# Audio encoder layer with sparse attention, tanh attention and routed experts

A Trainium2 kernel in raw Bass, and a series of changes to it. Each change is traced through the code, then its result is given.

The kernel runs in stages: `norms_and_ranks`, `sequences`, `tanh_attention`, `route` and `experts`, over NB = 16 sequences of 750 tokens that are halved to S = 375. In a stage each engine has its own queue of steps. In the stages that loop, `rounds` or a local `run` gives most steps a lead, so that in round r a step handles sequence (in `experts`, block) r + lead, with a prologue, a hardware loop of `body` rounds and a tail. Inside a stage, engines are ordered by semaphores, most with counts that grow with the sequence or block index, and by the order of steps on each queue. In `tanh_attention` some buffers exist four times (`z`, `rows`, `h_in`), some twice (`ex`, `zT`), and others once (`pT`, `uT`, `rs[k]`, the PSUM tensors).

## The inputs

The reference program's inputs, by name, type and shape:

~~~text
x: float32 [16, 750, 128]
L0_tok_q_w: float32 [128, 128]
L0_tok_q_b: float32 [128]
L0_tok_k_w: float32 [128, 128]
L0_tok_k_b: float32 [128]
L0_tok_v_w: float32 [128, 128]
L0_tok_v_b: float32 [128]
L0_tok_o_w: float32 [128, 128]
L0_tok_o_b: float32 [128]
L0_tok_ln1_g: float32 [128]
L0_tok_ln1_b: float32 [128]
L0_tok_f1_w: float32 [128, 512]
L0_tok_f1_b: float32 [512]
L0_tok_f2_w: float32 [512, 128]
L0_tok_f2_b: float32 [128]
L0_tok_ln2_g: float32 [128]
L0_tok_ln2_b: float32 [128]
L0_tok_conv_w: float32 [128, 128, 3]
L0_tok_conv_b: float32 [128]
L0_attn_attention_weights: float32 [128, 128]
L0_ffn_Wr: float32 [128, 8]
L0_ffn_br: float32 [8]
L0_ffn_W1: float32 [8, 128, 512]
L0_ffn_b1: float32 [8, 512]
L0_ffn_W2: float32 [8, 512, 128]
L0_ffn_b2: float32 [8, 128]
~~~

## The kernel

This version passes the check below. Parts that the changes do not touch are left out, as marked.

~~~python
from contextlib import ExitStack
import concourse.bass as bass
from concourse import mybir
import numpy as np
F32 = mybir.dt.float32
BF16 = mybir.dt.bfloat16
I32 = mybir.dt.int32
ALU = mybir.AluOpType
ACT = mybir.ActivationFunctionType
AX = mybir.AxisListType
NB, L, D = 16, 750, 128
H = 8
HD = D // H
SCALE = float(HD) ** -0.5
K_TOP = max(1, int(L * 0.2))
EPS = 1e-5
FF = 512
TT = 125
NT = L // TT
HALF = L // 2
NG = NB * H
JT = 76
NJ = 2 * JT
PARTS = 6
KR = PARTS * HD
S = L // 2
ST = S // TT
NTILE = NB * ST
E = 8
EH = 512
BLK = 128
ROUNDER = 1.5 * 2.0 ** 23
CUTS = 4
NBLK = (NB * S) // BLK + E
assert NT * TT == L and ST * TT == S and K_TOP + 2 == NJ and NG == 128
COLS = ["o_b", "ln1_g", "ln1_b", "f2_b", "ln2_g", "ln2_b", "conv_b", "f1_b0", "f1_b1", "f1_b2", "f1_b3"]
def rounds(eng, steps, count, body, first):
    def round_of(r, i=0):
        for lead, step in steps:
            b = r + lead
            if not isinstance(i, int) or 0 <= b < count:
                step(body * i + b, b % body, i + b // body)
    leads = [lead for lead, _ in steps]
    loops = (count - max(leads) - first) // body
    for r in range(-max(leads), first):
        round_of(r)
    with eng.Fori(0, loops) as i:
        for r in range(first, first + body):
            round_of(r, i)
    for r in range(first + body * loops, count - min(leads)):
        round_of(r)
def wait_before(eng, semaphore, count):
    if not isinstance(count, int) or count > 0:
        eng.wait_ge(semaphore, count)
def stage3_tensors(sb):
    return {
# ... lines 57 to 75 left out
    }
def stage3_loads(c, io):
    rows = {n: io[n].rearrange("(a n) -> a n", a=1).to_broadcast([TT, D]) for n in ("L0_tok_k_b", "L0_tok_v_b")}
    return [(c["wkv"][:, 0:D], io["L0_tok_k_w"]), (c["wkv"][:, D:2 * D], io["L0_tok_v_w"]),
# ... lines 80 to 84 left out
def norms_and_ranks(nc, t, io):
    BUFS = 4
    with ExitStack() as ctx:
        def sb(name, shape, dt=F32):
            return ctx.enter_context(nc.sbuf_tensor(name, shape, dt))
        def sem(name):
            return ctx.enter_context(nc.semaphore(name))
# ... lines 92 to 102 left out
        rank = sb("rank", [NG, L])
        rank_bf = sb("rank_bf", [NG, L], BF16)
        xT_ps = [ctx.enter_context(nc.psum_tensor(f"xT_ps{p}", [D, 2, 512], F32)) for p in range(2)]
        q_ps = [ctx.enter_context(nc.psum_tensor(f"q_ps{p}", [D, 2, 512], F32)) for p in range(2)]
        w_loaded = sem("w_loaded")
        const_loaded = sem("const_loaded")
        const_set = sem("const_set")
        x_loaded = [sem(f"x_loaded1{p}") for p in range(BUFS)]
        xT_done = sem("xT_done1")
        xT_ready = sem("xT_ready1")
        q_done = sem("q_done")
        q_ready = sem("q_ready")
        q_stored = [sem(f"q_stored{p}") for p in range(BUFS)]
# ... lines 116 to 123 left out
        with nc.Block() as block:
            @block.sync
            def _(sp):
                sp.dma_start(t["ident"][:, :], io["c_ident"]).then_inc(w_loaded, 16)
                sp.dma_start(wq[:, :], io["L0_tok_q_w"]).then_inc(w_loaded, 16)
                sp.dma_start(qb[:, :], io["L0_tok_q_b"].rearrange("(a n) -> a n", a=1).to_broadcast([TT, D])).then_inc(w_loaded, 16)
                def load(b, p, j):
                    wait_before(sp, xT_done, b - BUFS + 1)
                    sp.dma_start(x_in[p][:, :, :], x_v[bass.ds(b, 1), :, :, :].rearrange("b p n d -> (b p) n d")).then_inc(x_loaded[p], 16)
                rounds(sp, [(3, load)], NB, BUFS, 2)
                loads = stage3_loads(t["stage3"], io)
                for dst, src in loads:
                    sp.dma_start(dst, src).then_inc(const_loaded, 16)
                sp.wait_ge(const_loaded, 16 * len(loads))
                sp.wait_ge(ranks_ready, 1)
                sp.dma_start(io["rank_rows"], rank_bf[:, :]).then_inc(ranks_out, 16)
                sp.wait_ge(ranks_out, 16)
            @block.gpsimd
            def _(pool):
                c = t["stage3"]
                done = [0]
                def chain(ins):
                    done[0] += 1
                    ins.then_inc(const_set, 1)
                    pool.wait_ge(const_set, done[0])
                chain(pool.memset(c["mean"][:, :], 1.0 / D))
                chain(pool.memset(c["eps"][:, :], EPS))
                chain(pool.memset(c["v_pad"][:, :, :, :], 0.0))
                for odd in range(2):
                    chain(pool.memset(c["v_pad"][:, :, odd:H:2, HD * (1 - odd):HD * (1 - odd) + 1], 1.0))
                chain(pool.memset(c["kT"][KR:KR + 3, :, :], -1.0))
                chain(pool.memset(c["fu"][:, :], 0.0))
                for k in range(3):
                    chain(pool.memset(c["attp"][:, k, :], 0.0))
                chain(pool.memset(c["att"][:, :], 0.0))
                pool.wait_ge(const_loaded, 16 * len(stage3_loads(c, io)))
                chain(pool.tensor_copy(c["iota_bf"][:, :], c["iota"][:, :]))
                pool.wait_ge(w_loaded, 48)
                chain(pool.tensor_copy(c["ident_bf"][:, :], t["ident"][:, :]))
            @block.tensor
            def _(pe):
                pe.wait_ge(w_loaded, 48)
                def turn_x(b, p, j):
                    pe.wait_ge(x_loaded[p], 16 * j + 16)
                    for n in range(NT):
                        mm = pe.transpose(xT_ps[p % 2][:, n // 3, (n % 3) * TT:(n % 3 + 1) * TT],
                                          x_in[p][:, n, :], t["ident"][0:TT, 0:TT])
                    mm.then_inc(xT_done, 1)
                def project(b, p, j):
                    pe.wait_ge(xT_ready, b + 1)
                    wait_before(pe, q_ready, b - 1)
                    for n in range(NT):
                        mm = pe.matmul(q_ps[p % 2][0:TT, n // 3, (n % 3) * D:(n % 3 + 1) * D],
                                       xT[p % 2][:, n * TT:(n + 1) * TT], wq[:, :], start=True, stop=True)
                    mm.then_inc(q_done, 1)
                rounds(pe, [(1, turn_x), (0, project)], NB, BUFS, 2)
                pe.wait_ge(norm_ready, NB)
                for n in range(NT):
                    mm = pe.transpose(xT_ps[0][:, n // 3, (n % 3) * TT:(n % 3 + 1) * TT], qn_tok[:, n, :],
                                      t["ident"][0:TT, 0:TT])
                mm.then_inc(norms_turned, 1)
                pe.wait_ge(ranks_ready, 1)
                for n in range(NT):
                    mm = pe.transpose(q_ps[0][0:TT, n // 3, (n % 3) * NG:(n % 3 + 1) * NG], rank[:, n * TT:(n + 1) * TT],
                                      t["ident"][:, :])
                mm.then_inc(ranks_turned, 1)
            @block.scalar
            def _(act):
                act.preload_act_table_set("natural_log_exp_and_others")
                for p in range(BUFS):
                    act.sem_inc(q_stored[p], 16)
                def take_xT(b, p, j):
                    act.wait_ge(xT_done, b + 1)
                    act.activation(xT[p % 2][:, :].rearrange("p (a c) -> p a c", a=2), xT_ps[p % 2][:, :, 0:HALF],
                                   ACT.Copy).then_inc(xT_ready, 1)
                def square(b, p, j):
                    act.wait_ge(q_ready, b + 1)
                    wait_before(act, norm_ready, b - 1)
                    act.activation(sq[p % 2][:, :], q_sb[p][:, :], ACT.Square).then_inc(sq_ready, 1)
                    act.dma_start(io["q_rows"][bass.ds(b, 1), :, :].rearrange("b p n -> (b p) n"), q_sb[p][:, :]).then_inc(q_stored[p], 16)
                rounds(act, [(1, take_xT), (0, square)], NB, BUFS, 2)
                for p in range(BUFS):
                    act.wait_ge(q_stored[p], 16 * (NB // BUFS) + 16)
            @block.vector
            def _(dve):
                step = [0]
                def chain(ins):
                    step[0] += 1
                    ins.then_inc(top, 1)
                    dve.wait_ge(top, step[0])
                chain(dve.memset(ones[:, :], 1.0))
# ... lines 215 to 245 left out
def sequences(nc, t, io):
    P_TILES = ["xT", "k", "v"]
    A_ONLY = [f"kt{i}" for i in range(4)] + ["g0", "g1"] + [f"max{i}" for i in range(2 * H)] + ["mt"] + [f"s{h}" for h in range(H)]
    E_TILES = ["c2", "m2", "cv", "ht"]
    D_ONLY = ["sc", "o", "c1", "m1", "f0", "f1", "f2", "f3", "ff"]
    A_TILES = [step for part, step in order() if step in P_TILES + A_ONLY]
    D_TILES = [step for part, step in order() if step in E_TILES + D_ONLY]
    A_SLOTS = 2
    FIRST_A, FIRST_D = A_TILES.index("xT"), D_TILES.index("sc")
    EMPTY = [("P", name) for name in A_TILES[FIRST_A:] if name not in P_TILES] + [("ADE", "xT"), ("ADE", "k")] \
# ... lines 256 to 258 left out
    A_PER = len(A_TILES) // A_SLOTS
    D_PER = len(D_TILES)
# ... lines 261 to 264 left out
    with ExitStack() as ctx:
        def sb(name, shape, dt=F32):
            return ctx.enter_context(nc.sbuf_tensor(name, shape, dt))
        def sem(name):
            return ctx.enter_context(nc.semaphore(name))
# ... lines 270 to 280 left out
        G = sb("G", [TT, NT, H, NJ], BF16)
        GT = sb("GT", [JT, 2, H * L], BF16)
# ... lines 283 to 306 left out
        a_ps = [ctx.enter_context(nc.psum_tensor(f"a_ps{s}", [128, 2, 512], F32)) for s in range(A_SLOTS)]
        d_ps = ctx.enter_context(nc.psum_tensor("d_ps", [128, 2, 512], F32))
        pv_ps = ctx.enter_context(nc.psum_tensor("pv_ps", [128, 512], F32))
        at_ps = ctx.enter_context(nc.psum_tensor("at_ps", [128, 512], F32))
# ... lines 311 to 344 left out
        def a_slot(name):
            return A_TILES.index(name) % A_SLOTS
        def a_count(name, b):
            return A_PER * (b if name in P_TILES else b + 1) + A_TILES.index(name) // A_SLOTS + 1
# ... lines 349 to 352 left out
        def d_count(name, b):
            return D_PER * (b + 1 if name in E_TILES else b) + D_TILES.index(name) + 1
        def await_a(eng, what, name, b):
            wait_before(eng, what[a_slot(name)], a_count(name, b))
        def col(name):
            return cols[:, COLS.index(name):COLS.index(name) + 1]
        def gate(eng):
            eng.sem_inc(gates[eng], 1)
        def two(ap):
# ... lines 362 to 364 left out
        KTS = TT + 1
# ... lines 366 to 368 left out
        def run(eng, part_p, part_a, part_d, part_e, hand_on=None):
            SHARE = {"P": (part_p, 1), "A": (part_a, 0), "D": (part_d, -1), "E": (part_e, -2)}
            def round_of(b, pb, parts="PADE"):
                for part, step in ORDER:
                    steps, lead = SHARE[part]
                    if hand_on and (parts, step) in EMPTY:
                        hand_on(step, b + lead)
                    if part in parts and step in steps:
                        steps[step](b + lead, (pb + lead) % 2)
            round_of(-1, 1, "P")
            round_of(0, 0, "PA")
            round_of(1, 1, "PAD")
            with eng.Fori(0, NB // 2 - 2) as i:
                round_of(2 * i + 2, 0)
                round_of(2 * i + 3, 1)
            round_of(NB - 2, 0)
            round_of(NB - 1, 1, "ADE")
            round_of(NB, 0, "DE")
            round_of(NB + 1, 1, "E")
        ORDER = order()
        with nc.Block() as block:
            @block.sync
            def _(sp):
                sp.sem_inc(h_stored, 16)
                def load(b, pb):
                    await_a(sp, a_done, "xT", b - 1)
                    gate(sp)
# ... lines 396 to 417 left out
            def _(pool):
                def take_off(x, n, out, whole, part):
                    def go(b, pb):
                        pool.wait_ge(rounded[x], 2 * b + n)
                        pool.tensor_tensor(out, whole, part, ALU.subtract).then_inc(reduced[x], 1)
                    return go
                def copy_q(b, pb):
                    pool.wait_ge(rounded["q"], 2 * b + 2)
                    gate(pool)
                    for src, to in Q_COPIES:
                        ins = pool.tensor_copy(qst[:, :, to, :], qst[:, :, src, :])
                    ins.then_inc(copied["q"], 1)
                def residual_bias(b, pb):
                    pool.wait_ge(d_free, d_count("o", b))
                    gate(pool)
                    pool.tensor_scalar(aob[:, :], ao[:, :], col("ln2_b"), None, ALU.add).then_inc(aob_ready, 1)
                run(pool, {"q_rest": take_off("q", 1, q_rest[:, :, :], q_in[:, :, :], qst[:, :, 0, :]),
                           "q_third": take_off("q", 2, qst[:, :, 5, :], q_rest[:, :, :], qst[:, :, 3, :]),
                           "q_copy": copy_q,
                           "k_rest": take_off("k", 1, k_rest[:, :, :], kf[:, :, :], kst[:, :, 0, :]),
                           "k_third": take_off("k", 2, kst[:, :, 2, :], k_rest[:, :, :], kst[:, :, 1, :])},
                    {}, {"o": residual_bias}, {})
# ... lines 440 to 621 left out
            def _(act):
# ... lines 623 to 648 left out
                def round_part(x, n, out, whole, last_read):
                    def go(b, pb):
# ... lines 651 to 653 left out
                        else:
                            act.wait_ge(reduced[x], 2 * b + 1)
                        act.activation(out, whole, ACT.Copy).then_inc(rounded[x], 1)
                    return go
                def x_there(b):
                    return {"q": lambda: act.wait_ge(q_loaded, 16 * b + 16), "k": lambda: await_a(act, a_free, "k", b)}
                def take_pv(b, pb):
                    act.wait_ge(pv_done[0], b + 1)
                    act.wait_ge(pv_done[1], b + 1)
                    act.activation(au[:, :, :].rearrange("p a c -> p (a c)"), pv_ps[:, 0:2 * NJ], ACT.Copy).then_inc(au_ready, 1)
                def take_sc(b, pb):
                    act.wait_ge(d_done, d_count("sc", b))
                    act.activation(two(attT[:, :]), d_ps[:, :, 0:HALF], ACT.Copy).then_inc(d_free, 1)
                def take_o(b, pb):
                    act.wait_ge(d_done, d_count("o", b))
# ... lines 669 to 677 left out
                def take_m(i):
                    def go(b, pb):
                        act.wait_ge(d_done, d_count(f"m{i}", b))
                        act.activation(two(sq[:, :]), d_ps[:, :, 0:HALF], ACT.Ln, bias=eps[:, :]).then_inc(d_free, 1)
                        act.wait_ge(d_free, d_count(f"m{i}", b))
                        act.activation(sq[:, :], sq[:, :], ACT.Exp, scale=-0.5).then_inc(rstd_ready, 1)
# ... lines 684 to 692 left out
                def take_h(b, pb):
                    act.wait_ge(d_done, d_count("ht", b))
                    act.wait_ge(h_stored, 16 * b + 16)
                    act.activation(h_sb[:, :], d_ps[0:TT, 0, 0:ST * D], ACT.Copy).then_inc(h_ready, 1)
                    act.wait_ge(h_ready, b + 1)
                    act.sem_inc(d_free, 1)
# ... lines 699 to 721 left out
            def _(dve):
                def one_hots(part):
                    def go(b, pb):
# ... lines 725 to 730 left out
                        if part == NT - 1:
                            ins.then_inc(g_ready, 1)
                    return go
                def slot_rows(b, pb):
                    dve.wait_ge(rank_loaded, 16 * b + 16)
                    wait_before(dve, d_done, d_count("sc", b - 1))
                    for jt in range(2):
                        ins = dve.tensor_scalar(GT[:, jt, :], rank_bc[:, :], slot_id[:, jt:jt + 1], None, ALU.is_equal)
                    ins.then_inc(gt_ready, 1)
                def take_k(b, pb):
                    await_a(dve, a_done, "k", b)
# ... lines 742 to 745 left out
                def take_v(b, pb):
                    await_a(dve, a_done, "v", b)
                    wait_before(dve, pv_done[1], b)
                    for a in range(2):
                        for odd in range(2):
                            ins = dve.tensor_tensor(
# ... lines 752 to 754 left out
                                .to_broadcast([TT, 3, H // 2, HD]), ALU.add)
                    ins.then_inc(a_free[a_slot("v")], 1)
                def take_kT(i):
                    def go(b, pb):
# ... lines 759 to 783 left out
                def take_att(b, pb):
# ... lines 785 to 787 left out
                    for odd in range(2):
                        dve.reciprocal(rden[:, :, odd:4:2], at[:, :, odd:4:2, HD * (1 - odd)]).then_inc(att_step, 1)
                    dve.wait_ge(att_step, 7 * b + 2)
                    for odd in range(2):
# ... lines 792 to 795 left out
                    dve.wait_ge(att_step, 7 * b + 4)
                    dve.tensor_copy(attp[:, 0, :], att[:, :]).then_inc(att_step, 1)
                    dve.wait_ge(att_step, 7 * b + 5)
                    dve.tensor_tensor(att_rest[:, :], att[:, :], attp[:, 0, :], ALU.subtract).then_inc(att_step, 1)
                    dve.wait_ge(att_step, 7 * b + 6)
                    dve.tensor_copy(attp[:, 1, :], att_rest[:, :]).then_inc(att_step, 1)
                    dve.wait_ge(att_step, 7 * b + 7)
                    dve.tensor_tensor(attp[:, 2, :], att_rest[:, :], attp[:, 1, :], ALU.subtract).then_inc(attp_ready, 1)
                def copy_k(b, pb):
                    dve.wait_ge(rounded["k"], 2 * b + 2)
                    for src, to in K_COPIES:
                        ins = dve.tensor_copy(kst[:, :, to, :], kst[:, :, src, :])
                    ins.then_inc(copied["k"], 1)
                def residual1(b, pb):
                    dve.wait_ge(d_free, d_count("o", b))
# ... lines 811 to 864 left out
ACT_KT = ()
ACT_F = (0, 1, 2, 3)
K_COPIES = ((0, 3), (0, 5), (1, 4))
Q_COPIES = ((0, 1), (0, 2), (3, 4))
# ... lines 869 to 876 left out
def tanh_attention(nc, t, io):
    BUFS = 4
    with ExitStack() as ctx:
        def sb(name, shape, dt=F32):
            return ctx.enter_context(nc.sbuf_tensor(name, shape, dt))
        def sem(name):
            return ctx.enter_context(nc.semaphore(name))
# ... lines 884 to 889 left out
        rows = [sb(f"rows{p}", [TT, ST, 2 * D]) for p in range(BUFS)]
        zero_row = sb("zero_row", [1, 2 * D])
        stats = [sb(f"ln_stats{k}", [TT, ST, 6]) for k in range(2)]
        mv = [sb(f"ln_mv{k}", [TT, ST, 2]) for k in range(2)]
        ve = [sb(f"ln_ve{k}", [TT, ST]) for k in range(2)]
        rs = [sb(f"ln_rs{k}", [TT, ST]) for k in range(2)]
        zT = [sb(f"zT{p}", [D, S]) for p in range(2)]
        pT = sb("pT", [D, S])
        th = sb("tanh_s", [TT, ST, S])
        ex = [sb(f"exp_s{p}", [TT, ST, S]) for p in range(2)]
        rden = sb("rden4", [TT, ST])
        uT = sb("uT4", [D, S])
        zT_ps = ctx.enter_context(nc.psum_tensor("zT_ps", [128, 512], F32))
        pT_ps = ctx.enter_context(nc.psum_tensor("pT_ps", [128, 512], F32))
        s_ps = ctx.enter_context(nc.psum_tensor("s_ps", [128, ST, 512], F32))
        o_ps = ctx.enter_context(nc.psum_tensor("o_ps4", [128, 512], F32))
        uT_ps = ctx.enter_context(nc.psum_tensor("uT_ps", [128, 512], F32))
        l_ps = ctx.enter_context(nc.psum_tensor("l_ps", [128, 512], F32))
# ... lines 908 to 917 left out
        n_ready = [sem(f"n_ready4{k}") for k in range(2)]
        rows_stored = [sem(f"rows_stored{p}") for p in range(BUFS)]
        zero_made = sem("zero_made")
        logits = t["logits"]
        rows_v = io["token_rows"][1:1 + NB * S, :].rearrange("(b n p) d -> b p n d", n=ST, p=TT)
        def run(eng, steps):
            rounds(eng, steps, NB, BUFS, 2)
        with nc.Block() as block:
            @block.sync
            def _(sp):
                sp.dma_start(aw[:, :], io["L0_attn_attention_weights"]).then_inc(w4, 16)
                sp.dma_start(wr[:, :], io["L0_ffn_Wr"]).then_inc(w4, 16)
                sp.dma_start(brc[:, :], io["L0_ffn_br"].rearrange("(a n) -> a n", a=1).to_broadcast([TT, E])).then_inc(w4, 16)
                def load(b, p, j):
                    wait_before(sp, hh_ready, ST * (b - BUFS + 1))
                    sp.dma_start(h_in[p][:, :, :].rearrange("p n d -> p (n d)"),
                                 io["h_rows"][bass.ds(b, 1), :, :].rearrange("b p n -> (b p) n")).then_inc(h_loaded[p], 16)
                def store(b, p, j):
                    sp.wait_ge(n_ready[1], b + 1)
                    sp.dma_start(rows_v[bass.ds(b, 1), :, :, :].rearrange("b p n d -> (b p) n d"), rows[p][:, :, :]).then_inc(rows_stored[p], 16)
                def load_expert(b, p, j):
                    assert BUFS == 4 and NB == 2 * E
                    e = 2 * j + p // 2
                    if p % 2 == 0:
                        pieces = [(t["w1"][:, bass.ds(e, 1), :].rearrange("d e h -> d (e h)"),
                                   io["L0_ffn_W1"][bass.ds(e, 1), :, :].rearrange("e d h -> (e d) h")),
                                  (t["b1"][:, bass.ds(e * EH, EH)], io["L0_ffn_b1"][bass.ds(e, 1), :].to_broadcast([128, EH]))]
                    else:
                        pieces = [(t["w2"][:, bass.ds(e * (EH // 128), EH // 128), :],
                                   io["L0_ffn_W2"][bass.ds(e, 1), :, :].rearrange("e (c p) d -> p (e c) d", p=128)),
                                  (t["b2"][:, bass.ds(e * D, D)], io["L0_ffn_b2"][bass.ds(e, 1), :].to_broadcast([128, D]))]
                    for dst, src in pieces:
                        sp.dma_start(dst, src).then_inc(t["experts_loaded"], 16)
                sp.wait_ge(zero_made, 1)
                sp.dma_start(io["token_rows"][0:1, :], zero_row[:, :]).then_inc(zero_made, 16)
                for p in range(BUFS):
                    sp.sem_inc(rows_stored[p], 16)
                run(sp, [(4, load), (0, load_expert), (-1, store)])
                sp.wait_ge(zero_made, 17)
                for p in range(BUFS):
                    sp.wait_ge(rows_stored[p], 16 * (NB // BUFS) + 16)
            @block.gpsimd
            def _(pool):
                pool.memset(zero_row[:, :], 0.0).then_inc(zero_made, 1)
                pool.memset(minus_half[:, :], -0.5).then_inc(set4, 1)
                pool.wait_ge(set4, 1)
                def power(k):
                    def go(b, p, j):
                        pool.wait_ge(ve_ready[k], b + 1)
                        pool.tensor_tensor(rs[k][:, :], ve[k][:, :], minus_half[:, :], ALU.pow).then_inc(rs_ready[k], 1)
                    return go
                run(pool, [(3, power(0)), (0, power(1))])
            @block.tensor
            def _(pe):
                pe.wait_ge(w4, 48)
                def turn_z(b, p, j):
                    pe.wait_ge(n_ready[0], b + 1)
                    for n in range(ST):
                        mm = pe.transpose(zT_ps[:, n * TT:(n + 1) * TT], z[p][:, n, 0:D], t["ident"][0:TT, 0:TT])
                    mm.then_inc(zT_done, 1)
                def project(b, p, j):
                    pe.wait_ge(zT_ready, b + 1)
                    pe.matmul(pT_ps[:, 0:S], aw[:, :], zT[p % 2][:, :], start=True, stop=True).then_inc(pT_done, 1)
                def scores(b, p, j):
                    pe.wait_ge(pT_ready, b + 1)
                    wait_before(pe, th_ready, b)
                    for n in range(ST):
                        mm = pe.matmul(s_ps[0:TT, n, 0:S], zT[p % 2][:, n * TT:(n + 1) * TT], pT[:, :], start=True, stop=True)
                    mm.then_inc(s_done, 1)
                def attend(b, p, j):
                    pe.wait_ge(ex_ready, b + 1)
                    wait_before(pe, hh_ready, ST * b)
                    for m in range(ST):
                        for n in range(ST):
                            mm = pe.matmul(o_ps[0:TT, m * (D + 1):(m + 1) * (D + 1)], ex[p % 2][:, n, m * TT:(m + 1) * TT],
                                           z[p][:, n, :], start=(n == 0), stop=(n == ST - 1))
                    mm.then_inc(o_done, 1)
                def turn_u(b, p, j):
                    pe.wait_ge(n_ready[1], b + 1)
                    for n in range(ST):
                        mm = pe.transpose(uT_ps[:, n * TT:(n + 1) * TT], rows[p][:, n, 0:D], t["ident"][0:TT, 0:TT])
                    mm.then_inc(uT_done, 1)
                def router(b, p, j):
                    pe.wait_ge(uT_ready, b + 1)
                    pe.wait_ge(l_ready, b + 1)
                    for n in range(ST):
                        mm = pe.matmul(l_ps[0:TT, n * E:(n + 1) * E], uT[:, n * TT:(n + 1) * TT], wr[:, :], start=True, stop=True)
                    mm.then_inc(l_done, 1)
                run(pe, [(1, project), (2, turn_z), (-2, turn_u), (0, attend), (1, scores), (-2, router)])
            @block.scalar
            def _(act):
                def take_z(b, p, j):
                    act.wait_ge(zT_done, b + 1)
                    act.activation(zT[p % 2][:, :], zT_ps[:, 0:S], ACT.Copy).then_inc(zT_ready, 1)
                def exps(b, p, j):
                    act.wait_ge(s_done, b + 1)
                    act.activation(th[:, :, :], s_ps[0:TT, :, 0:S], ACT.Tanh).then_inc(th_ready, 1)
                    act.wait_ge(th_ready, b + 1)
                    act.activation(ex[p % 2][:, :, :], th[:, :, :], ACT.Exp).then_inc(ex_ready, 1)
                def take_u(b, p, j):
                    act.wait_ge(uT_done, b + 1)
                    act.activation(uT[:, :], uT_ps[:, 0:S], ACT.Copy).then_inc(uT_ready, 1)
                run(act, [(2, take_z), (-2, take_u), (1, exps)])
            @block.vector
            def _(dve):
                for p in range(BUFS):
                    dve.memset(z[p][:, :, D:D + 1], 1.0).then_inc(t["z_set"], 1)
                dve.sem_inc(l_ready, 1)
                dve.wait_ge(t["z_set"], BUFS)
                dve.wait_ge(w4, 48)
                def variance(k, src, b):
# ... lines 1029 to 1034 left out
                    dve.wait_ge(mv_ready[k], ST * b + ST)
                    dve.tensor_scalar(ve[k][:, :], mv[k][:, :, 1], EPS, None, ALU.add).then_inc(ve_ready[k], 1)
                def normalize(k, src, dst, b):
                    dve.wait_ge(rs_ready[k], b + 1)
                    for n in range(ST):
                        ins = dve.tensor_scalar(dst(n), src(n), mv[k][:, n, 0:1], rs[k][:, n:n + 1], ALU.subtract, ALU.mult)
                    ins.then_inc(n_ready[k], 1)
                def h_variance(b, p, j):
                    dve.wait_ge(h_loaded[p], 16 * j + 16)
                    variance(0, lambda n: h_in[p][:, n, :], b)
                def z_rows(b, p, j):
                    normalize(0, lambda n: h_in[p][:, n, :], lambda n: z[p][:, n, 0:D], b)
                def take_p(b, p, j):
                    dve.wait_ge(pT_done, b + 1)
                    dve.tensor_copy(pT[:, :], pT_ps[:, 0:S]).then_inc(pT_ready, 1)
                def residual(b, p, j):
                    dve.wait_ge(o_done, b + 1)
                    o = o_ps[0:TT, 0:ST * (D + 1)].rearrange("p (n d) -> p n d", n=ST)
# ... lines 1053 to 1059 left out
                    variance(1, lambda n: rows[p][:, n, D:2 * D], b)
                def u_rows(b, p, j):
                    normalize(1, lambda n: rows[p][:, n, D:2 * D], lambda n: rows[p][:, n, 0:D], b)
                def take_logits(b, p, j):
                    dve.wait_ge(l_done, b + 1)
                    dve.tensor_tensor(logits[:, bass.ds(b * ST, ST), :], l_ps[0:TT, 0:ST * E].rearrange("p (n e) -> p n e", n=ST),
                                      brc[:, :].unsqueeze(1).to_broadcast([TT, ST, E]), ALU.add).then_inc(l_ready, 1)
                run(dve, [(1, take_p), (-1, u_rows), (3, h_variance), (0, residual), (3, z_rows), (-2, take_logits)])
def route(nc, t, io):
    with ExitStack() as ctx:
        def sb(name, shape, dt=F32):
            return ctx.enter_context(nc.sbuf_tensor(name, shape, dt))
        def sem(name):
            return ctx.enter_context(nc.semaphore(name))
# ... lines 1074 to 1089 left out
        owner = sb("owner", [TT, NBLK])
        slot = sb("slot_f", [TT, NTILE])
        first = sb("first_slot", [TT, NTILE])
        slot_row = sb("slot_row", [TT, BLK])
        row_id = sb("row_id", [TT, NTILE])
        is_slot = sb("is_slot", [TT, NTILE, BLK])
        in_block = sb("in_block", [TT, NTILE, 2, NBLK])
        rows_f = sb("rows_f", [BLK, NBLK])
        dest_f = sb("dest_f", [BLK, NBLK])
        gate = sb("gate_tok", [TT, NTILE])
        i_ps = ctx.enter_context(nc.psum_tensor("i_ps", [128, 512], F32))
        p_ps = ctx.enter_context(nc.psum_tensor("p_ps", [128, 512], F32))
        t_ps = ctx.enter_context(nc.psum_tensor("t_ps", [128, 512], F32))
        const5 = sem("const5")
        hot_ready = sem("hot_ready")
        counted = sem("counted")
        diff_ready = sem("diff_ready")
        gate_exp = sem("gate_exp")
        step5 = sem("step5")
        hot_slots = sem("hot_slots")
        inverted = sem("inverted")
        with nc.Block() as block:
            @block.sync
            def _(sp):
                sp.dma_start(e_id[:, :], io["c_e_id"].to_broadcast([TT, E])).then_inc(const5, 16)
                sp.dma_start(upper[:, :], io["c_upper"]).then_inc(const5, 16)
                sp.dma_start(blk_row[:, :], io["c_blk"].to_broadcast([TT, NBLK])).then_inc(const5, 16)
                sp.dma_start(slot_row[:, :], io["c_slot_row"].to_broadcast([TT, BLK])).then_inc(const5, 16)
                sp.dma_start(row_id[:, :], io["c_row_id"]).then_inc(const5, 16)
            @block.scalar
            def _(act):
                act.wait_ge(diff_ready, 1)
                act.activation(gate[:, :], best[:, :], ACT.Exp).then_inc(gate_exp, 1)
            @block.tensor
            def _(pe):
                pe.wait_ge(const5, 80)
                pe.wait_ge(hot_ready, 1)
                m = hot[:, :, :].rearrange("p t e -> p (t e)")
                pe.matmul(p_ps[0:TT, 0:NTILE * E], upper[:, :], m, start=True, stop=True)
                pe.matmul(t_ps[0:TT, 0:NTILE * E], ones[:, :], m, start=True, stop=True).then_inc(counted, 1)
                for n in range(NTILE):
                    if n % (NTILE // CUTS) == 0:
                        pe.wait_ge(hot_slots, n // (NTILE // CUTS) + 1)
                    mm = pe.matmul(i_ps[0:BLK, 0:2 * NBLK], is_slot[:, n, :], in_block[:, n, :, :].rearrange("p a j -> p (a j)"),
                                   start=(n == 0), stop=(n == NTILE - 1))
                mm.then_inc(inverted, 1)
            @block.vector
            def _(dve):
                n_step = [0]
                def chain(ins):
                    n_step[0] += 1
                    ins.then_inc(step5, 1)
                    dve.wait_ge(step5, n_step[0])
                def tiles(ap):
                    return ap.unsqueeze(2).to_broadcast([TT, NTILE, E])
                def experts(ap, n=NTILE):
                    return ap.unsqueeze(1).to_broadcast([TT, n, E])
                chain(dve.memset(ones[:, :], 1.0))
# ... lines 1148 to 1185 left out
                for c in range(CUTS):
# ... lines 1187 to 1194 left out
                    dve.tensor_tensor(in_block[:, at, 0, :], in_block[:, at, 0, :],
                                      row_id[:, at].unsqueeze(2).to_broadcast([TT, n, NBLK]), ALU.mult).then_inc(hot_slots, 1)
                dve.wait_ge(inverted, 1)
                chain(dve.tensor_copy(rows_f[:, :], i_ps[0:BLK, 0:NBLK]))
# ... lines 1199 to 1203 left out
def experts(nc, t, io):
    NC = EH // 128
    BODY = 6
    UB, OB = BODY, 3
    AHEAD = 4
    assert NBLK % BODY == 0
    with ExitStack() as ctx:
        def sb(name, shape, dt=F32):
            return ctx.enter_context(nc.sbuf_tensor(name, shape, dt))
        def sem(name):
            return ctx.enter_context(nc.semaphore(name))
# ... lines 1215 to 1222 left out
        uT_ps = [ctx.enter_context(nc.psum_tensor(f"uTb_ps{p}", [128, 512], F32)) for p in range(2)]
        h_ps = [ctx.enter_context(nc.psum_tensor(f"h_ps{p}", [128, 512], F32)) for p in range(2)]
        hT_ps = [ctx.enter_context(nc.psum_tensor(f"hT_ps{p}", [128, 512], F32)) for p in range(2)]
        o_ps = [ctx.enter_context(nc.psum_tensor(f"ob_ps{p}", [128, 512], F32)) for p in range(2)]
# ... lines 1227 to 1237 left out
        scattered = [sem(f"scattered{p}") for p in range(OB)]
        def run(eng, steps):
            rounds(eng, steps, NBLK, BODY, OB)
        def first_use(eng, held, j, m):
            e = eng.value_load(t["block_expert"][0:1, bass.ds(j, 1)], min_val=0, max_val=E - 1)
            held.append((isinstance(m, int), e))
            return e
        def second_use(eng, held, j, m):
            straight, e = held.pop(0)
            if straight != isinstance(m, int):
# ... lines 1248 to 1250 left out
        with nc.Block() as block:
            @block.gpsimd
            def _(pool):
                for r in range(-AHEAD, NBLK):
                    j = r + AHEAD
                    if j < NBLK:
                        wait_before(pool, res_ready, j - UB + 1)
                        pool.indirect_dma_start(out=rows[j % UB][:, :], out_offset=None, in_=io["token_rows"],
                                                in_offset=bass.IndirectOffsetOnAxis(ap=t["row"][:, j:j + 1], axis=0))\
                            .then_inc(gathered[j % UB], 16)
                    if r >= 0:
                        pool.wait_ge(res_ready, r + 1)
                        pool.indirect_dma_start(out=out_rows, out_offset=bass.IndirectOffsetOnAxis(ap=t["dest"][:, r:r + 1], axis=0),
                                                in_=res[r % OB][:, :], in_offset=None, bounds_check=NB * S - 1, oob_is_err=False)\
                            .then_inc(scattered[r % OB], 16)
                for p in range(OB):
                    pool.wait_ge(scattered[p], 16 * (NBLK // OB))
            @block.tensor
            def _(pe):
                pe.wait_ge(t["experts_loaded"], 16 * 4 * E)
                held = []
                def turn_u(j, k, m):
                    pe.wait_ge(gathered[k], 16 * m + 16)
                    pe.transpose(uT_ps[k % 2][:, 0:BLK], rows[k][:, 0:D], t["ident"][:, :]).then_inc(u_turned, 1)
                def up(j, k, m):
                    e = first_use(pe, held, j, m)
                    pe.wait_ge(uT_ready, j + 1)
                    pe.matmul(h_ps[k % 2][:, :], uT[k % 2][:, :], w1[:, bass.ds(e, 1), :].rearrange("p a h -> p (a h)"),
                              start=True, stop=True).then_inc(h_done, 1)
                def turn_h(j, k, m):
                    pe.wait_ge(h_ready, j + 1)
                    for c in range(NC):
                        mm = pe.transpose(hT_ps[k % 2][:, c * BLK:(c + 1) * BLK], hb[k % 2][:, c * 128:(c + 1) * 128], t["ident"][:, :])
                    mm.then_inc(h_turned, 1)
                def down(j, k, m):
                    e = second_use(pe, held, j, m)
                    pe.wait_ge(hT_ready, j + 1)
                    wait_before(pe, o_ready, j - 1)
                    for c in range(NC):
                        mm = pe.matmul(o_ps[k % 2][:, 0:D], hT[k % 2][:, c, :], w2[:, bass.ds(e * NC + c, 1), :].rearrange("p a d -> p (a d)"),
                                       start=(c == 0), stop=(c == NC - 1))
                    mm.then_inc(o_done, 1)
                run(pe, [(1, up), (0, down), (2, turn_u), (1, turn_h)])
            @block.scalar
            def _(act):
                def take_u(j, k, m):
                    act.wait_ge(u_turned, j + 1)
                    act.activation(uT[k % 2][:, :], uT_ps[k % 2][:, 0:BLK], ACT.Copy).then_inc(uT_ready, 1)
                def take_h(j, k, m):
                    act.wait_ge(h_turned, j + 1)
                    act.activation(hT[k % 2][:, :, :].rearrange("p c t -> p (c t)"), hT_ps[k % 2][:, :], ACT.Relu).then_inc(hT_ready, 1)
                run(act, [(2, take_u), (1, take_h)])
            @block.vector
            def _(dve):
                dve.wait_ge(t["experts_loaded"], 16 * 4 * E)
                held = []
                def add1(j, k, m):
                    e = first_use(dve, held, j, m)
                    dve.wait_ge(h_done, j + 1)
                    dve.tensor_tensor(hb[k % 2][:, :], h_ps[k % 2][:, :], b1[:, bass.ds(e * EH, EH)], ALU.add).then_inc(h_ready, 1)
                def add2(j, k, m):
                    e = second_use(dve, held, j, m)
                    dve.wait_ge(o_done, j + 1)
                    dve.tensor_tensor(ob[:, :], o_ps[k % 2][:, 0:D], b2[:, bass.ds(e * D, D)], ALU.add).then_inc(o_ready, 1)
                    dve.wait_ge(o_ready, j + 1)
                    dve.tensor_tensor(gated[:, :], ob[:, :], t["gate"][:, bass.ds(j, 1)].to_broadcast([BLK, D]), ALU.mult)\
                       .then_inc(gated_ready, 1)
                    dve.wait_ge(gated_ready, j + 1)
                    wait_before(dve, scattered[k % OB], 16 * (BODY // OB * m + k // OB))
                    dve.tensor_tensor(res[k % OB][:, :], gated[:, :], rows[k][:, D:2 * D], ALU.add).then_inc(res_ready, 1)
                run(dve, [(1, add1), (0, add2)])
def audio_tower(nc, io):
    with ExitStack() as ctx:
        def sb(name, shape, dt=F32):
            return ctx.enter_context(nc.sbuf_tensor(name, shape, dt))
        t = {"ident": sb("ident", [128, 128])}
        with nc.sbuf_tensor("rank_tok", [TT, NT, NG], F32) as rank_tok:
            t["rank_tok"] = rank_tok
            with ExitStack() as inner:
                t["stage3"] = stage3_tensors(lambda name, shape, dt=F32: inner.enter_context(nc.sbuf_tensor(name, shape, dt)))
                norms_and_ranks(nc, t, io)
                sequences(nc, t, io)
        t["z_set"] = ctx.enter_context(nc.semaphore("z_set"))
        t["experts_loaded"] = ctx.enter_context(nc.semaphore("experts_loaded"))
# ... lines 1335 to 1361 left out
def kernel(**inputs):
# ... lines 1363 to 1371 left out
    for name, a in laid.items():
        arrays[f"in_{name}"] = a
        io[name] = nc.dram_tensor(f"in_{name}", a.shape, mybir.dt.from_np(a.dtype), kind="ExternalInput").ap()
    io["out"] = nc.dram_tensor("out_0", (NB, S, D), F32, kind="ExternalOutput").ap()
    for name, shape, dt in (("q_rows", (NB, TT, NT * D), F32), ("rank_rows", (NG, L), BF16), ("h_rows", (NB, TT, ST * D), F32),
                            ("token_rows", (1 + NB * S, 2 * D), F32)):
        io[name] = nc.dram_tensor(name, shape, dt, kind="Internal").ap()
# ... lines 1379 to 1382 left out
~~~

## The check

Each version is built for the chip and then run in the instruction-level simulator with its race detector on. The run must end, and the outputs must be finite and agree with the reference within bounds. A version can fail by a data race (a PSUM bank conflict among them), a semaphore race, a deadlock, NaN or inf, wrong values, a read of memory that it has not written, or a refusal by the build. The simulator fills memory that was never written with NaN and refuses most reads of bytes that still belong to an earlier tile.

## Change 1, to the kernel above

~~~diff
--- before.py
+++ after.py
@@ -893,7 +893,7 @@
         mv = [sb(f"ln_mv{k}", [TT, ST, 2]) for k in range(2)]
         ve = [sb(f"ln_ve{k}", [TT, ST]) for k in range(2)]
         rs = [sb(f"ln_rs{k}", [TT, ST]) for k in range(2)]
-        zT = [sb(f"zT{p}", [D, S]) for p in range(2)]
+        zT = sb("zT", [D, S])
         pT = sb("pT", [D, S])
         th = sb("tanh_s", [TT, ST, S])
         ex = [sb(f"exp_s{p}", [TT, ST, S]) for p in range(2)]
@@ -921,7 +921,7 @@
         logits = t["logits"]
         rows_v = io["token_rows"][1:1 + NB * S, :].rearrange("(b n p) d -> b p n d", n=ST, p=TT)
         def run(eng, steps):
-            rounds(eng, steps, NB, BUFS, 2)
+            rounds(eng, steps, NB, BUFS, 1)
         with nc.Block() as block:
             @block.sync
             def _(sp):
@@ -952,7 +952,7 @@
                 sp.dma_start(io["token_rows"][0:1, :], zero_row[:, :]).then_inc(zero_made, 16)
                 for p in range(BUFS):
                     sp.sem_inc(rows_stored[p], 16)
-                run(sp, [(4, load), (0, load_expert), (-1, store)])
+                run(sp, [(3, load), (0, load_expert), (0, store)])
                 sp.wait_ge(zero_made, 17)
                 for p in range(BUFS):
                     sp.wait_ge(rows_stored[p], 16 * (NB // BUFS) + 16)
@@ -966,7 +966,7 @@
                         pool.wait_ge(ve_ready[k], b + 1)
                         pool.tensor_tensor(rs[k][:, :], ve[k][:, :], minus_half[:, :], ALU.pow).then_inc(rs_ready[k], 1)
                     return go
-                run(pool, [(3, power(0)), (0, power(1))])
+                run(pool, [(2, power(0)), (0, power(1))])
             @block.tensor
             def _(pe):
                 pe.wait_ge(w4, 48)
@@ -977,12 +977,12 @@
                     mm.then_inc(zT_done, 1)
                 def project(b, p, j):
                     pe.wait_ge(zT_ready, b + 1)
-                    pe.matmul(pT_ps[:, 0:S], aw[:, :], zT[p % 2][:, :], start=True, stop=True).then_inc(pT_done, 1)
+                    pe.matmul(pT_ps[:, 0:S], aw[:, :], zT[:, :], start=True, stop=True).then_inc(pT_done, 1)
                 def scores(b, p, j):
                     pe.wait_ge(pT_ready, b + 1)
                     wait_before(pe, th_ready, b)
                     for n in range(ST):
-                        mm = pe.matmul(s_ps[0:TT, n, 0:S], zT[p % 2][:, n * TT:(n + 1) * TT], pT[:, :], start=True, stop=True)
+                        mm = pe.matmul(s_ps[0:TT, n, 0:S], zT[:, n * TT:(n + 1) * TT], pT[:, :], start=True, stop=True)
                     mm.then_inc(s_done, 1)
                 def attend(b, p, j):
                     pe.wait_ge(ex_ready, b + 1)
@@ -1003,12 +1003,12 @@
                     for n in range(ST):
                         mm = pe.matmul(l_ps[0:TT, n * E:(n + 1) * E], uT[:, n * TT:(n + 1) * TT], wr[:, :], start=True, stop=True)
                     mm.then_inc(l_done, 1)
-                run(pe, [(1, project), (2, turn_z), (-2, turn_u), (0, attend), (1, scores), (-2, router)])
+                run(pe, [(1, turn_z), (1, project), (0, attend), (-1, turn_u), (1, scores), (-1, router)])
             @block.scalar
             def _(act):
                 def take_z(b, p, j):
                     act.wait_ge(zT_done, b + 1)
-                    act.activation(zT[p % 2][:, :], zT_ps[:, 0:S], ACT.Copy).then_inc(zT_ready, 1)
+                    act.activation(zT[:, :], zT_ps[:, 0:S], ACT.Copy).then_inc(zT_ready, 1)
                 def exps(b, p, j):
                     act.wait_ge(s_done, b + 1)
                     act.activation(th[:, :, :], s_ps[0:TT, :, 0:S], ACT.Tanh).then_inc(th_ready, 1)
@@ -1017,7 +1017,7 @@
                 def take_u(b, p, j):
                     act.wait_ge(uT_done, b + 1)
                     act.activation(uT[:, :], uT_ps[:, 0:S], ACT.Copy).then_inc(uT_ready, 1)
-                run(act, [(2, take_z), (-2, take_u), (1, exps)])
+                run(act, [(1, take_z), (-1, take_u), (1, exps)])
             @block.vector
             def _(dve):
                 for p in range(BUFS):
@@ -1064,7 +1064,7 @@
                     dve.wait_ge(l_done, b + 1)
                     dve.tensor_tensor(logits[:, bass.ds(b * ST, ST), :], l_ps[0:TT, 0:ST * E].rearrange("p (n e) -> p n e", n=ST),
                                       brc[:, :].unsqueeze(1).to_broadcast([TT, ST, E]), ALU.add).then_inc(l_ready, 1)
-                run(dve, [(1, take_p), (-1, u_rows), (3, h_variance), (0, residual), (3, z_rows), (-2, take_logits)])
+                run(dve, [(2, h_variance), (1, take_p), (2, z_rows), (0, residual), (-1, take_logits), (0, u_rows)])
 def route(nc, t, io):
     with ExitStack() as ctx:
         def sb(name, shape, dt=F32):
~~~

The change replaces the two `zT` buffers of `tanh_attention` with one, sets the first looped round to 1, gives some steps of every engine new leads, and puts the steps of the tensor and vector engines in a new order. Two things are to be checked: whether `scores` has finished reading `zT` before `take_z` writes the next sequence into it, and whether the new step orders leave no cycle of waits among the engines.

`take_z` writes `zT` for sequence b+1 once `zT_done` is b+2, a count that `turn_z` of b+1 gives in PE round b. `scores` of b, the last reader of `zT`, stands in PE round b-1, ahead of that transpose. The Trainium skill's page TensorE: Matmul & The Clock Gate states that matmuls start and complete in program order, so the count means the reads are over. Likewise `scores` of b precedes `project` of b+1 and `router` of b precedes `turn_u` of b+1, so `pT` and `uT` are read before they are overwritten.

In round r, DVE's `h_variance` of r+2 feeds Pool's `power(0)` of r+2, which has `power(1)` of r-1 directly before it, and `z_rows` of r+2 follows. `take_p` of r+1 needs `project` of r+1, whose `z_rows` ran one round earlier. `residual` of r needs `attend` of r, fed by `exps` in round r-1. `take_logits` of r-1 needs `turn_u` of r-1, served by `u_rows` one round back. `u_rows` of r needs `power(1)` of r, after this round's `residual`. On SP, `load` of r+3 wants the residuals through r-1, `store` of r wants `u_rows` of r, and the load for `h_variance` of r+2 left in SP round r-1. Every wait points to an earlier step or round, so no circle of waits forms. The lowest looped index is 1 - 1 = 0, so the loop runs no sequence below 0.

Verdict: it passes the check.

Result: the version passed the check.

## Change 2, on top of change 1

~~~diff
--- before.py
+++ after.py
@@ -952,7 +952,7 @@
                 sp.dma_start(io["token_rows"][0:1, :], zero_row[:, :]).then_inc(zero_made, 16)
                 for p in range(BUFS):
                     sp.sem_inc(rows_stored[p], 16)
-                run(sp, [(3, load), (0, load_expert), (0, store)])
+                run(sp, [(4, load), (0, load_expert), (-1, store)])
                 sp.wait_ge(zero_made, 17)
                 for p in range(BUFS):
                     sp.wait_ge(rows_stored[p], 16 * (NB // BUFS) + 16)
~~~

On the sync queue of `tanh_attention`, the change issues `load` one sequence further ahead and `store` one sequence later. Two things are to be checked: whether `load`'s wait on `hh_ready` can always be met without a `store` queued behind it, and whether `rounds` with a first looped round of 1 runs `load`, `load_expert` and `store` exactly once for each valid index.

`load` waits with `wait_before(sp, hh_ready, ST * (b - BUFS + 1))`. In SP round r it handles b = r+4 and wants 3 * (r+1), the residuals through r. Behind it stand `store` of r-1 and all later stores. DVE work up to `residual` of r reaches no further than `h_variance` of r+2, whose load left in SP round r-2. That residual uses one of four `rows` buffers, so the last store of the same buffer is that of r-4, issued in SP round r-3. No residual through r needs a store still queued, and the wait is met.

For leads 4, 0 and -1, `loops` is (16 - 4 - 1) // 4 = 2: the prologue covers rounds -4 to 0, the loop 1 to 8, the tail 9 to 16. `load` receives 0 to 4, 5 to 12, then 13 to 15. `load_expert` receives 0, 1 to 8, then 9 to 15. `store` receives none, 0 to 7, then 8 to 15. Every index from 0 to 15 occurs once, and the lowest looped one is 0.

Verdict: it passes the check.

Result: the version passed the check.

## Change 3, on top of change 1

~~~diff
--- before.py
+++ after.py
@@ -921,7 +921,7 @@
         logits = t["logits"]
         rows_v = io["token_rows"][1:1 + NB * S, :].rearrange("(b n p) d -> b p n d", n=ST, p=TT)
         def run(eng, steps):
-            rounds(eng, steps, NB, BUFS, 1)
+            rounds(eng, steps, NB, BUFS, 2)
         with nc.Block() as block:
             @block.sync
             def _(sp):
~~~

The change makes the loop of `rounds` in `tanh_attention` start at round 2 instead of round 1, for every engine. Two things are to be checked: whether prologue, loop and tail together run each step exactly once per sequence for every set of leads, and whether the `b`, `p` and `j` passed inside the loop give the right buffers and semaphore counts.

`loops` is `(count - max(leads) - first) // body`, now with first = 2. SP, largest lead 3, gets 2 trips: the loop covers rounds 2 to 9 and the tail 10 to 15. `load` receives 0 to 4, 5 to 12 and 13 to 15; `store` receives 0 and 1, 2 to 9 and 10 to 15. Pool, PE, Act and DVE get 3 trips over rounds 2 to 13. There lead 2 receives 0 to 3, then 4 to 15; lead 1 receives 0 to 2, 3 to 14, 15; lead 0 receives 0 and 1, 2 to 13, 14 and 15; lead -1 receives 0, 1 to 12, 13 to 15. Each step meets all sixteen sequences once.

In the loop a step is called as `step(body * i + b, b % body, i + b // body)`. Since body is 4, adding 4 * i leaves b % 4 unchanged and raises b // 4 by i, so p and j belong to the true sequence. `h_variance` at round 2 handles 4 + 4i with p = 0 and j = i + 1, and waits for `16 * j + 16`, the matching load of `h_in[0]`. Queue orders and counts therefore stay the same.

Verdict: it passes the check.

Result: the version passed the check.

## Change 4, on top of change 1

~~~diff
--- before.py
+++ after.py
@@ -1003,7 +1003,7 @@
                     for n in range(ST):
                         mm = pe.matmul(l_ps[0:TT, n * E:(n + 1) * E], uT[:, n * TT:(n + 1) * TT], wr[:, :], start=True, stop=True)
                     mm.then_inc(l_done, 1)
-                run(pe, [(1, turn_z), (1, project), (0, attend), (-1, turn_u), (1, scores), (-1, router)])
+                run(pe, [(1, project), (2, turn_z), (-2, turn_u), (0, attend), (1, scores), (-2, router)])
             @block.scalar
             def _(act):
                 def take_z(b, p, j):
~~~

The change reorders the tensor engine's steps in `tanh_attention`, giving `turn_z` lead 2 and `turn_u` and `router` lead -2, while the other engines keep their leads. Two things are to be checked: whether `rounds`, looping from round 1, calls `turn_u` and `router` only with sequences from 0 up, and whether `project`'s wait on `zT_ready` can be met while `take_u` waits on `uT_done`.

Inside the loop `i` is not an int, so `if not isinstance(i, int) or 0 <= b < count` tests no range. At round 1 a lead of -2 gives b = -1, p = 3. On the first trip `turn_u` of -1 waits for `n_ready[1]` at 0, transposes `rows[3]` and raises `uT_done` to 1. `router` of -1 then waits for `uT_ready` at 0 and `l_ready` at 0, so nothing holds it.

`project` of b precedes `turn_u` of b-3 in PE round b-1, and `take_z` of b is behind `take_u` of b-3, which wants `uT_done` at b-2. The extra call supplies that count one round early, so `project` is served. `project` of 2 has only `take_z` of 2 to wait for, and no `take_u` precedes that one.

The same extra count releases `take_u` of 0, right behind `take_z` of 2 on Act. It writes `uT` while `router` of -1 reads it, unordered: a data race. `rows[3]` is also not yet filled by `u_rows` of 3, a second fault beside the race.

Verdict: it fails with a data race.

Result: the version failed with a data race.

~~~text
RaceCondition: Single-core race (core 0)
READ(uT4) without proper synchronization with prior op WRITE(uT4) which is Activation instruction #568, but this READ is only synchronized with Activation instructions through #567.
Prior Instruction I-6350 : ACT Activation wait:S[uT_done]>=R[Activation_tmp_6347] out=[dt.float32@uT4_set:[[375, 128], [1, 375]]] in=[dt.float32@uT_ps_set:[[512, 128], [1, 375]], 0, 1, 0] func=ActivationFunctionType.Copy  update:S[uT_ready]++1
Current Instruction I-6116 :  PE Matmult wait:S[l_ready]>=R[PE_tmp_6076] out=[dt.float32@l_ps_set:[[512, 125], [1, 8]]] in=[dt.float32@router_w_set:[[8, 128], [1, 8]], dt.float32@uT4_set:[[375, 128], [1, 125]]] start_tensor_calc=True stop_tensor_calc=True tile_size=(128, 128) tile_position=(0, 0) 
~~~
